# A change to a kernel

A Trainium2 kernel in raw Bass. Each change is traced through the code before it is run; then its result is given, and at the end why.

## The inputs

From the reference program:

~~~python
kernel_name = 'mk_xattn_ffn_d1_seqx_r4_190d19'
~~~

The reference program's inputs, by name, type and shape:

~~~text
x: float32 [16, 256, 256]
ctx_1024: float32 [16, 256, 256]
L0_xattn_Wq: float32 [256, 16, 64]
L0_xattn_bq: float32 [16, 64]
L0_xattn_Wk: float32 [256, 16, 64]
L0_xattn_bk: float32 [16, 64]
L0_xattn_Wv: float32 [256, 16, 64]
L0_xattn_bv: float32 [16, 64]
L0_xattn_Wo: float32 [16, 64, 256]
L0_xattn_bo: float32 [256]
L0_ffn_wq: float32 [256, 256]
L0_ffn_bq: float32 [256]
L0_ffn_wk: float32 [256, 256]
L0_ffn_bk: float32 [256]
L0_ffn_wv: float32 [256, 256]
L0_ffn_bv: float32 [256]
L0_ffn_wo: float32 [256, 256]
L0_ffn_bo: float32 [256]
L0_ffn_ln1_g: float32 [256]
L0_ffn_ln1_b: float32 [256]
L0_ffn_ln2_g: float32 [256]
L0_ffn_ln2_b: float32 [256]
L0_ffn_wr: float32 [256, 8]
L0_ffn_w1: float32 [8, 256, 1024]
L0_ffn_b1: float32 [8, 1024]
L0_ffn_w2: float32 [8, 1024, 256]
L0_ffn_b2: float32 [8, 256]
~~~

## The kernel

This version passes the check below. Parts that the changes do not touch are left out, as marked.

~~~python
from contextlib import ExitStack
import concourse.bass as bass
from concourse import mybir
F32 = mybir.dt.float32
F32R = mybir.dt.float32r
BF16 = mybir.dt.bfloat16
I32 = mybir.dt.int32
U32 = mybir.dt.uint32
ALU = mybir.AluOpType
ACT = mybir.ActivationFunctionType
AX_X = mybir.AxisListType.X
P = 128
# ... lines 13 to 15 left out
def xattn_moe(nc, x, ctx, Wq, bq, Wk, bk, Wv, bv, Wo, bo, swq, sbq, swk, sbk, swv, sbv, swo, sbo,
              g1, b1n, g2, b2n, wr, w1, b1, w2, b2, out):
    B, S, D = x.shape
    _, H, HD = Wq.shape
    E, _, F = w1.shape
    T = B * S
    C = -(-T // 4)
    KD, TT = D // P, S // P
    HT = H * HD // P
    SD = D // H
    GX, GY = H // 2, H // 4
    FT = F // P
# ... lines 28 to 36 stand in the diff
    whole = ExitStack()
    with whole:
        def sem(name):
            return whole.enter_context(nc.semaphore(name))
        def psum(name):
            return whole.enter_context(nc.psum_tensor(name, [P, 512], F32))
        def keep(name, shape, dt=F32):
            return whole.enter_context(nc.sbuf_tensor(name, shape, dt))
# ... lines 45 to 47 left out
        Dn = [psum(f"dense{k}") for k in range(2)]
        ident = keep("ident", [P, P])
# ... lines 50 to 52 left out
        desc = keep("desc", [P, E])
        g2c, b2c = keep("g2c", [P, KD]), keep("b2c", [P, KD])
        part_a = ExitStack()
        def sa(name, shape, dt=F32):
            return part_a.enter_context(nc.sbuf_tensor(name, shape, dt))
        def pair(name, shape):
            return sa(name + "_hi", shape, F32R), sa(name + "_lo", shape, F32R)
        Wqs, Wks, Wvs = (pair(n, [P, KD, H * HD]) for n in ("Wq", "Wk", "Wv"))
        Wos = pair("Wo", [P, HT, D])
        swqs, swks, swvs, swos = (pair(n, [P, KD, D]) for n in ("swq", "swk", "swv", "swo"))
# ... lines 63 to 76 left out
        OY = sa("self_out_T", [P, 2, S])
        O2 = sa("O2", [P, TT, D])
        tf = sa("affine_T", [P, KD, S])
        xt, ct, tn, xb, z, zk, xk, n2 = (sa(n, [P, TT, D]) for n in
                                         ("xt", "ct", "tn", "xb", "z", "zk", "xk", "n2"))
        bo_r, sbo_r = sa("bo_r", [P, D]), sa("sbo_r", [P, D])
# ... lines 83 to 85 left out
        wrs = sa("wrs", [P, KD, E])
        NX = P // 2 + HT
        nm = sa("neg_max", [P, TT, NX])
        nmy = sa("self_neg_max", [P, TT, H])
# ... lines 90 to 95 stand in the diff
        rcx, rcy = sa("rcx", [P, TT * 2]), sa("rcy", [P, TT * 4])
        st = sa("ln_st", [P, TT, 6])
        zs, xs = ((st, sa(f"mv_{n}", [P, TT, 2]), rs) for n, rs in (("z_n1", rs_zn), ("x_n2", rs_xn)))
        stats = {"z": zs, "n1": zs, "x": xs, "n2": xs}
        R = sa("route", [P, TT, 16])
        mr = sa("masked_ranks", [P, TT, 2, E])
        eq, m1 = mr[:, 0, :, :], mr[:, 1, :, :]
        L2 = sa("L2", [P, TT, E])
        M = sa("masks", [P, TT, 2, E], BF16)
        slot, oob = L2[:, :, 0:2], L2[:, :, 2:4]
        slot_u = sa("slot_u", [P, TT, 2], U32)
        tok_i = sa("tok_i", [P, TT], I32)
        part_a.close()
        part_c = ExitStack()
        def sc(name, shape, dt=F32):
            return part_c.enter_context(nc.sbuf_tensor(name, shape, dt))
        w1s, w2s = sc("w1s", [P, KD, F]), sc("w2s", [P, FT, D])
        W1 = [(sc(f"W1h{k}", [P, KD, F], F32R), sc(f"W1l{k}", [P, KD, F], F32R)) for k in range(2)]
        W2 = [(sc(f"W2h{k}", [P, FT, D], F32R), sc(f"W2l{k}", [P, FT, D], F32R)) for k in range(2)]
        b1e = [sc(f"b1e{k}", [P, FT]) for k in range(2)]
        b2e = [sc(f"b2e{k}", [P, D]) for k in range(2)]
        Xg = [sc(f"Xg{k}", [P, 2, D]) for k in range(2)]
        XTf = sc("XTf", [P, KD, 256])
        XT = [(sc(f"XTh{k}", [P, KD, 256], F32R), sc(f"XTl{k}", [P, KD, 256], F32R)) for k in range(2)]
# ... lines 120 to 126 stand in the diff
        tabs, tabf = sc("tabs", [NI, 2, P], I32), sc("tabf", [NI, 2, P])
# ... lines 128 to 147 stand in the diff
        rs_link = {n: sem(f"rs_link_{n}") for n in ("x", "z", "n1", "n2")}
        bn_link = {n: sem(f"bn_link_{n}") for n in ("x", "z", "n1", "n2")}
        ln_done = {n: sem(f"ln_{n}") for n in ("x", "z", "n1", "n2")}
        dense_full, dense_hi, dense_free = ([sem(f"dense{k}_{n}") for k in range(2)] for n in ("full", "hi", "free"))
        scoresT_full, scoresT_exp = ([sem(f"scoresT{k}_{n}") for k in range(2)] for n in ("full", "exp"))
        scores_full, scores_free = ([sem(f"scores{k}_{n}") for k in range(2)] for n in ("full", "free"))
# ... lines 154 to 159 left out
        st_base, st_n2, st_r = sem("st_base"), sem("st_n2"), sem("st_r")
# ... lines 161 to 173 left out
        wo_stage = O[:, :, :].rearrange("p a b -> p (a b)").rearrange("p (t n) -> p t n", n=D)
        def by_row(w):
            return w.rearrange("(k p) n -> p k n", p=P)
        weight_parts = [
# ... lines 178 to 185 left out
            ((xk[:, :, :], by_row(swv)), split(xk[:, :, :], [m[:, :, :] for m in swvs])),
# ... lines 187 to 190 left out
        def first(b, n=1):
            return isinstance(b, int) and b < n
        def hold(eng, s, value):
            eng.wait_ge(s, value)
            if not isinstance(value, int):
                eng.nop(nofuse=True)
# ... lines 197 to 205 left out
        LOOP, LOOP_END = 4, B - 3
# ... lines 207 to 291 left out
        def pe_qk(pe, i, kind, n):
# ... lines 293 to 296 left out
            if n == 0:
                pe.wait_ge(*is_free("T0" if kind == "q" else "T1", i))
                if first(b):
                    pe.wait_ge(w_lo, 1 if kind == "q" else 2)
# ... lines 301 to 327 left out
        def pe_Y1(pe, i, t):
# ... lines 329 to 336 left out
            for q in range(TT):
                for s in range(2):
                    rows = slice(64 * s, 64 * s + 3 * SD)
# ... lines 340 to 381 left out
        def pe_Y2(pe, i, u):
# ... lines 383 to 390 left out
            for j in range(2):
                for s in range(2):
                    rows = slice(64 * s, 64 * s + 3 * SD + 1)
# ... lines 394 to 491 left out
        def pe_P3aT(pe, i):
# ... lines 493 to 497 left out
            pe_transpose_in(pe, O2, dense("P3aT")).then_inc(dense_full[dbank["P3aT"]], 1)
# ... lines 499 to 514 left out
        def pe_logits(pe, i):
# ... lines 516 to 519 left out
            for t in range(TT):
                for k in range(KD):
                    last = pe.matmul(dense("logits")[:, t * E:(t + 1) * E], tf[:, k, t * P:(t + 1) * P], wrs[:, k, :],
# ... lines 523 to 539 left out
        def pe_biases(pe):
# ... lines 541 to 543 left out
            for t in range(HT):
                pe.matmul(Op[1][:, 0:D], bvc[:, t:t + 1].to_broadcast([P, P]), wo_stage[:, t, :],
                          start=t == 0, stop=t == HT - 1)
            for t in range(KD):
                last = pe.matmul(Op[1][:, D:2 * D], sbvc[:, t:t + 1].to_broadcast([P, P]), n2[:, t, :],
                                 start=t == 0, stop=t == KD - 1)
            last.then_inc(bias_full, 1)
        cnt_full, idsT_full = sem("cnt_full"), sem("idsT_full")
        xt_hi, pool_link, vx_ones, pool_b2, ld_tab2 = (sem(n) for n in (
            "xt_hi", "pool_link", "vx_ones", "pool_b2", "ld_tab2"))
        ld_b1, ld_b2 = [sem(f"ld_b1_{k}") for k in range(2)], [sem(f"ld_b2_{k}") for k in range(2)]
        cx_full, m1_full, m2_full = sem("cx_full"), sem("m1_full"), sem("m2_full")
        xt_ready, relu_done, h_hi, h_ready, y_ready = (sem(n) for n in (
# ... lines 557 to 573 stand in the diff
            body(0)
            with eng.Fori(1, NG // 8 - 1) as j:
                body(j)
            body(NG // 8 - 1)
        def c_T(pe, j, k):
# ... lines 579 to 582 left out
            if not (first(j) and k == 0):
                pe.wait_ge(xtf_ready, g)
            for q in range(2):
                for d in range(KD):
                    last = pe.transpose(bank(TB)[:, d, q * P:(q + 1) * P], Xg[r][:, q, d * P:(d + 1) * P], ident[:, :])
            last.then_inc(cx_full, 1)
        def c_M1(pe, j, k):
# ... lines 590 to 593 left out
            for c in range(4):
                if not (first(j) and k == 0):
# ... lines 596 to 602 left out
        def c_M2(pe, j, k):
            g, e2, r = j * 8 + k, (k // 4) % 2, k % 2
            pe.wait_ge(h_ready, g * 4 + 4)
            if not (first(j) and k < 2):
                pe.wait_ge(y_ready, g - 1)
# ... lines 608 to 613 left out
        def _(pe):
# ... lines 615 to 732 left out
            iterations(pe, body)
            for k in range(2):
                pe.wait_ge(dense_free[k], D_USE[k].total())
# ... lines 736 to 742 stand in the diff
                    if k < 7 or not (isinstance(j, int) and j == NG // 8 - 1):
                        c_T(pe, j, k + 1) if k < 7 else c_T(pe, j + 1, 0)
                    c_M1(pe, j, k)
                    if k or not first(j):
                        c_M2(pe, j, k - 1)
            groups(pe, body_c)
            c_M2(pe, NG // 8 - 1, 7)
        @blk.scalar
        def _(act):
            def split_hi(tensors):
                for n in tensors:
                    act.wait_ge(ld_w[n], 16)
                    for src, h, _ in weight_parts[n][1]:
                        last = act.activation(h, src, ACT.Copy)
                    last.then_inc(w_hi, 1)
            def T(i, n):
                b, job = i + 1, f"T{n}"
# ... lines 760 to 763 left out
            def qk(i, kind, n):
                b, job = i + 1, f"{kind}{n}"
# ... lines 766 to 768 left out
                dst, bias = (QT, bqc) if kind == "q" else (KT, bkc)
# ... lines 770 to 791 left out
            def x_exp(i, p):
                if not has(i):
                    return
                for s in range(2):
                    act.wait_ge(scoresT_full[s], ST_USE.upto(f"X{p}", i))
                    wait_some(act, x2_av, i * H + 2 * p - 1 + s if not first(i) or p else 0)
# ... lines 798 to 806 left out
            def y_out_T(i, g):
# ... lines 808 to 814 left out
                act.activation(OY[:, g % 2, :], Op[1][:, 0:S], ACT.Copy).then_inc(oy_out, 1)
# ... lines 816 to 969 left out
            act.wait_ge(ids_ready, 1)
# ... lines 971 to 975 left out
            act.activation(bb[2][:, :], bb[2][:, :], ACT.Exp).then_inc(exb, 1)
# ... lines 977 to 985 left out
        def _(dve):
# ... lines 987 to 989 left out
            dve.tensor_tensor(pick_x[:, :], ident[:, 0:HT], ident[:, 64:64 + HT], ALU.add).then_inc(consts, 1)
# ... lines 991 to 996 left out
            def ln_stats(n, src, b):
                st, mv, _ = stats[n]
# ... lines 999 to 1005 left out
            def ln_apply(n, src, dst, b):
                _, mv, rs = stats[n]
# ... lines 1008 to 1080 left out
            def xnorm(i, g):
# ... lines 1082 to 1089 left out
                dve.tensor_tensor(O[:, :, g * 2 * HD:(g + 1) * 2 * HD].rearrange("p q (a c) -> p q a c", a=2),
                                  o[:, :, :, 0:HD], r.unsqueeze(3).to_broadcast([P, TT, 2, HD]),
                                  ALU.mult).then_inc(xo_norm, 1)
            def ynorm(i, g):
# ... lines 1094 to 1104 left out
                dve.tensor_tensor(O2[:, :, g * 4 * SD:(g + 1) * 4 * SD].rearrange("p q (a c) -> p q a c", a=4),
                                  o[:, :, :, 0:SD], r.unsqueeze(3).to_broadcast([P, TT, 4, SD]),
                                  ALU.mult).then_inc(dense_free[dbank[job]], 1)
# ... lines 1108 to 1153 left out
            def over(ap, n=TT):
                return ap.unsqueeze(2).to_broadcast([P, n, E])
            def router(b, part):
# ... lines 1157 to 1159 left out
                L = R[:, :, 0:E]
                if part == 0:
                    dve.wait_ge(*is_full("logits", b + 3))
                    if not first(b):
                        dve.wait_ge(st_r, b * 16)
                    dve.tensor_copy(R[:, :, 0:E], dense("logits")[:, 0:TT * E].rearrange("p (t e) -> p t e", e=E))\
# ... lines 1166 to 1169 left out
                    link(dve.tensor_tensor(m1[:, :, :], eq[:, :, :], each(desc[:, :]), ALU.mult))
                elif part == 1:
                    link(dve.tensor_reduce(R[:, :, 10], m1[:, :, :], AX_X, ALU.max))
                    link(dve.tensor_tensor(m1[:, :, :], each(desc[:, :]), over(R[:, :, 10]), ALU.is_equal))
                    link(dve.scalar_tensor_tensor(L2[:, :, :], m1[:, :, :], -3.0e38, L, ALU.mult, ALU.add))
                elif part == 2:
                    link(dve.tensor_reduce(R[:, :, 13], L2[:, :, :], AX_X, ALU.max))
                    link(dve.tensor_tensor(eq[:, :, :], L2[:, :, :], over(R[:, :, 13]), ALU.is_equal))
                    link(dve.tensor_tensor(L2[:, :, :], eq[:, :, :], each(desc[:, :]), ALU.mult))
# ... lines 1179 to 1183 left out
            def ranks(b, part):
# ... lines 1185 to 1187 left out
                if part == 0:
                    dve.wait_ge(*is_full("ranks", b + 3))
                    dve.wait_ge(masks_ready, b + 1)
                    dve.tensor_tensor(mr[:, :, :, :], dense("ranks")[:, 0:32].rearrange("p (t a e) -> p t a e", t=TT, a=2),
                                      M[:, :, :, :], ALU.mult).then_inc(dense_free[dbank["ranks"]], 1)
                    link(dve.tensor_tensor(macc[:, :], macc[:, :], M[:, 0, :, :].rearrange("p a e -> p (a e)"),
                                           ALU.add))
                    dve.tensor_tensor(macc[:, :], macc[:, :], M[:, 1, :, :].rearrange("p a e -> p (a e)"), ALU.add)\
                       .then_inc(macc_ready, 1)
                    dve.wait_ge(*is_free("ranks", b + 3))
                    link(dve.tensor_reduce(R[:, :, 8:10], mr[:, :, :, :], AX_X, ALU.add))
                elif part == 1:
                    link(dve.tensor_scalar(slot[:, :, :], R[:, :, 10:12], -float(C), float(E * C), ALU.mult, ALU.add))
                    link(dve.tensor_tensor(slot[:, :, 0], slot[:, :, 0], R[:, :, 8], ALU.add))
                    link(dve.scalar_tensor_tensor(slot[:, :, 1], slot[:, :, 1], float(C - 1), R[:, :, 9],
                                                  ALU.add, ALU.subtract))
                else:
                    link(dve.tensor_scalar(oob[:, :, :], R[:, :, 8:10], float(C), FAR, ALU.is_ge, ALU.mult))
                    link(dve.tensor_tensor(slot[:, :, :], slot[:, :, :], oob[:, :, :], ALU.add))
                    if not first(b):
                        dve.wait_ge(scattered, b * 64)
                    link(dve.tensor_copy(tok_i[:, :], tok_f[:, :]))
                    link(dve.tensor_scalar(tok_f[:, :], tok_f[:, :], float(S), None, ALU.add))
# ... lines 1211 to 1213 left out
            lnx_apply(0)
            split_lo([0])
            T_lo(-1, 0)
            T_lo(-1, 1)
            split_lo([1])
            dve.wait_ge(ld_small, 16 * SMALL)
            for s in zeroed:
                dve.wait_ge(s, 16)
            lnx_stats(1)
            qk_lo(-1, "q", 0)
            qk_lo(-1, "k", 0)
            lnx_apply(1)
# ... lines 1226 to 1240 left out
            def body(i):
                lnz_stats(i - 1)
                T_lo(i, 0)
                if first(i):
                    split_lo([3])
                    dve.wait_ge(bias_full, 1)
                    dve.tensor_tensor(bo_r[:, :], Op[1][:, 0:D], bo_r[:, :], ALU.add)
                    dve.tensor_tensor(sbo_r[:, :], Op[1][:, D:2 * D], sbo_r[:, :], ALU.add).then_inc(bias_ready, 1)
# ... lines 1249 to 1268 left out
                if first(i):
# ... lines 1270 to 1317 left out
            link(dve.tensor_copy(cnt[:, :], Dn[1][:, 0:16]))
            link(dve.tensor_copy(tabf[:, :, :], tabs[:, :, :]))
            link(dve.tensor_scalar(spos_i[:, :], spos_i[:, :], C - 1, None, ALU.bitwise_and))
            link(dve.tensor_copy(spos[:, :], spos_i[:, :]))
            link(dve.tensor_tensor(own_e[:, :], own_e[:, :], cnt[0:NI, 0:E], ALU.mult))
            link(dve.tensor_reduce(cnt_own[:, :], own_e[:, :], AX_X, ALU.add))
# ... lines 1324 to 1332 stand in the diff
                r1, r2, f1, f2, v1, v2 = (Rv[:, :, c] for c in range(8, 14))
                dve.tensor_tensor(ex[:, :, :], Rv[:, :, 0:E], over(v1, NT), ALU.subtract).then_inc(exb_in, 1)
                dve.tensor_tensor(bb[2][:, :], v2, v1, ALU.subtract).then_inc(exb_in, 1)
                dve.wait_ge(exb, 2)
                link(dve.tensor_reduce(bb[0][:, :], ex[:, :, :], AX_X, ALU.add))
                link(dve.reciprocal(bb[1][:, :], bb[0][:, :]))
                link(dve.tensor_tensor(bb[2][:, :], bb[2][:, :], bb[1][:, :], ALU.mult))
                link(dve.tensor_tensor(ex[:, :, :], each(desc[:, :], NT), over(f2, NT), ALU.is_equal))
                link(dve.tensor_tensor(ex[:, :, :], ex[:, :, :], each(cnt[:, 0:E], NT), ALU.mult))
                link(dve.tensor_reduce(bb[3][:, :], ex[:, :, :], AX_X, ALU.add))
                link(dve.tensor_tensor(bb[3][:, :], bb[3][:, :], r2, ALU.add))
                link(dve.scalar_tensor_tensor(bb[4][:, :], r1, float(C), bb[1][:, :], ALU.is_lt, ALU.mult))
                link(dve.scalar_tensor_tensor(bb[5][:, :], bb[3][:, :], float(C), bb[2][:, :], ALU.is_lt, ALU.mult))
# ... lines 1346 to 1359 stand in the diff
                dve.wait_ge(we_hi, e * 2 + 1)
                dve.tensor_tensor(W1[e2][1][:, :, :], w1s[:, :, :], f32(W1[e2][0][:, :, :]),
                                  ALU.subtract).then_inc(we_lo, 1)
                dve.wait_ge(we_hi, e * 2 + 2)
                dve.tensor_tensor(W2[e2][1][:, :, :], w2s[:, :, :], f32(W2[e2][0][:, :, :]),
                                  ALU.subtract).then_inc(we_lo, 1)
            def xt_split(j, k):
                g, r = j * 8 + k, k % 2
                dve.wait_ge(xtf_ready, g + 1)
                if not (first(j) and k < 2):
# ... lines 1370 to 1372 left out
                dve.tensor_tensor(XT[r][1][:, :, :], XTf[:, :, :], f32(XT[r][0][:, :, :]),
                                  ALU.subtract).then_inc(xt_ready, 1)
            def hid_lo(j, k):
                g = j * 8 + k
                for c in range(4):
                    dve.wait_ge(h_hi, g * 4 + c + 1)
                    o = slice(2 * c, 2 * c + 2)
                    dve.tensor_tensor(HT_[k % 2][1][:, o, :], hid[c % 2][:, :, :], f32(HT_[k % 2][0][:, o, :]),
                                      ALU.subtract).then_inc(h_ready, 1)
            def y_out(j, k):
# ... lines 1383 to 1393 stand in the diff
            def body_c(j):
                for k in range(8):
                    if k % 4 == 1 and not (k == 5 and isinstance(j, int) and j == NG // 8 - 1):
                        weights(j * 2 + k // 4 + 1, 1 - k // 4)
                    if k < 7 or not (isinstance(j, int) and j == NG // 8 - 1):
                        xt_split(j, k + 1) if k < 7 else xt_split(j + 1, 0)
                    hid_lo(j, k)
                    if k or not first(j):
# ... lines 1402 to 1418 stand in the diff
            def link(ins):
                n[0] += 1
                ins.then_inc(pool_link, 1)
                hold(pool, pool_link, n[0])
            link(pool.memset(ident[:, :], 0.0))
            link(pool.affine_select(out=ident[:, :], in_=ident[:, :], compare_op=ALU.not_equal, fill=1.0, base=0,
                                    pattern=[[-1, P]], channel_multiplier=1))
            pool.memset(neghalf[:, :], -0.5).then_inc(pool_consts, 1)
            pool.wait_ge(pool_consts, 1)
            def rsqrt(name, b):
                _, mv, rs = stats[name]
                hold(pool, mv_done[name], b + 1)
                pool.tensor_scalar(rs[:, :], mv[:, :, 1], EPS, None, ALU.add).then_inc(rs_link[name], 1)
                hold(pool, rs_link[name], b + 1)
                pool.tensor_tensor(rs[:, :], rs[:, :], neghalf[:, :], ALU.pow).then_inc(rs_done[name], 1)
            def both(ap):
                return ap[:, :].unsqueeze(1).to_broadcast([P, TT, D])
            rsqrt("x", 0)
            link(pool.memset(upper[:, :], 1.0))
            link(pool.affine_select(out=upper[:, :], in_=upper[:, :], compare_op=ALU.is_gt, fill=0.0, base=0,
                                    pattern=[[1, P]], channel_multiplier=-1))
# ... lines 1440 to 1442 left out
            few = nm[:, 0, 0:E].bitcast(I32)
            link(pool.iota(few, pattern=[[-1, E]], base=E, channel_multiplier=0))
            link(pool.tensor_copy(desc[:, :], few))
            link(pool.memset(nm[:, :, :], 0.0))
# ... lines 1447 to 1452 stand in the diff
            pool.wait_ge(w_lo, 2)
            pool.memset(Vx[:, :, :, HD:HD + 1], 1.0).then_inc(vx_ones, 1)
            pool.wait_ge(ld_small, 16 * SMALL)
            def scatter(b):
                if not has(b):
                    return
                hold(pool, slots_ready, b + 1)
                if first(b):
                    for s in zeroed:
                        hold(pool, s, 16)
                for t in range(TT):
                    for a in range(2):
                        pool.indirect_dma_start(slot_d[a], bass.IndirectOffsetOnAxis(slot_u[:, t, a:a + 1], 0),
                                                tok_i[:, t:t + 1], None, bounds_check=E * C - 1,
                                                oob_is_err=False).then_inc(scattered, 16)
            def xb_bias(b):
                if not has(b):
                    return
                hold(pool, ld_r, b * 16 + 16)
                if first(b):
                    hold(pool, bias_ready, 1)
                pool.tensor_tensor(xb[:, :, :], xb[:, :, :], both(bo_r), ALU.add).then_inc(xb_ready, 1)
            def base(b):
                if not has(b):
                    return
                hold(pool, is_free("P3am", b + 2)[0], is_free("P3am", b + 2)[1])
                hold(pool, xk_ready, b + 1)
                pool.tensor_tensor(xk[:, :, :], zk[:, :, :], xk[:, :, :], ALU.add).then_inc(base_ready, 1)
            def keep_copies(b):
                if not has(b):
                    return
                hold(pool, ln_done["z"], b + 1)
                if not first(b):
                    hold(pool, st_base, b * 16)
                pool.tensor_copy(xk[:, :, :], xb[:, :, :]).then_inc(xk_ready, 1)
                if not first(b):
                    hold(pool, ln_done["n2"], b)
                pool.tensor_tensor(zk[:, :, :], z[:, :, :], both(sbo_r), ALU.add).then_inc(zk_ready, 1)
            def body(i):
# ... lines 1492 to 1494 left out
                base(i - 2)
# ... lines 1496 to 1500 left out
            hold(pool, ld_tab, 16)
            pool.iota(spos_i[:, :], pattern=[[1, P]], base=0, channel_multiplier=P).then_inc(pool_b, 1)
            pool.memset(own_e[:, :], 1.0).then_inc(pool_b2, 1)
            hold(pool, pool_b2, 1)
            pool.affine_select(out=own_e[:, :], in_=own_e[:, :], compare_op=ALU.is_ge, fill=0.0, base=0,
                               pattern=[[-(C // P), E]], channel_multiplier=1).then_inc(pool_b2, 1)
# ... lines 1507 to 1543 stand in the diff
                sp.dma_start(dst, src, allow_slow_non_contiguous=True).then_inc(ld_small, 16)
                count[0] += 1
            count = [0]
            def rows(a, b):
                return a[b, :, :].rearrange("(t p) d -> p t d", p=P) if isinstance(b, int) else \
                    a[bass.ds(b, 1), :, :].rearrange("a (t p) d -> p (a t) d", p=P)
            def tokens(a, b):
                return rows(a.rearrange("(b s) d -> b s d", s=S), b)
            def load_x(b):
                sp.dma_start(xt[:, :, :], rows(x, b)).then_inc(ld_x, 16)
            def load_c(b):
                sp.dma_start(ct[:, :, :], rows(ctx, b)).then_inc(ld_c, 16)
            def load_r(b):
                sp.dma_start(xb[:, :, :], rows(x, b)).then_inc(ld_r, 16)
            load_x(0)
            load_c(0)
            def load_weights(tensors):
                for n in tensors:
                    if n == 3:
                        sp.wait_ge(w_lo, 1)
                    (dst, src), _ = weight_parts[n]
# ... lines 1565 to 1574 left out
            small(wrs[:, :, :], wr.rearrange("(k p) e -> p k e", p=P))
            assert count[0] == SMALL, count[0]
            load_weights([2])
# ... lines 1578 to 1586 stand in the diff
                    return
                sp.wait_ge(scores_free[0], S_USE[0].upto("negy", i))
                for s in range(2):
                    sp.dma_start(SQ[64 * s + 3 * SD:64 * s + 3 * SD + 1, :, :].bitcast(F32),
                                 my[s * HT:(s + 1) * HT, :]).then_inc(shift_placed, 16)
            def store_qk(i):
                if not has(i - 1):
                    return
                for n, (job, pt, order) in enumerate((("P2q", q_parts, (0, 1, 0)), ("P2k", k_parts, (0, 0, 1)))):
# ... lines 1596 to 1600 left out
            def place_qk(i, t):
# ... lines 1602 to 1607 left out
                for n, dst in enumerate((SQ, SK)):
# ... lines 1609 to 1613 left out
            def body(i):
# ... lines 1615 to 1621 left out
                if has(i - 3):
                    sp.wait_ge(slots_ready, i - 2)
                    sp.dma_start(route_d[i - 3] if isinstance(i, int) else
                                 route_d[bass.ds(i - 3, 1), :, :].rearrange("a p c -> (a p) c"),
# ... lines 1626 to 1632 stand in the diff
                if has(i - 2):
                    sp.wait_ge(ln_done["n2"], i - 1)
                    sp.dma_start(tokens(n2_d, i - 2), n2[:, :, :]).then_inc(st_n2, 16)
# ... lines 1636 to 1641 left out
            for s in (st_base, st_n2, st_r):
                sp.wait_ge(s, B * 16)
            sp.wait_ge(scattered, B * 64)
            sp.wait_ge(cnt_full, 1)
            for a in range(2):
                sp.dma_start(tabs[:, a, :], slot_d[a].rearrange("(n p) a -> n (p a)", p=P))\
# ... lines 1648 to 1650 left out
            def at(a, e, pattern):
                return a[bass.ds(e, 1)].rearrange(pattern, p=P) if not isinstance(e, int) else \
                    a[e:e + 1].rearrange(pattern, p=P)
            def load_expert(e, e2):
                if not first(e):
                    sp.wait_ge(we_lo, e * 2 - 1)
                sp.dma_start(w1s[:, :, :], at(w1, e, "a (k p) f -> p (a k) f")).then_inc(ld_w1, 16)
                if not first(e):
                    sp.wait_ge(we_lo, e * 2)
                sp.dma_start(w2s[:, :, :], at(w2, e, "a (f p) d -> p (a f) d")).then_inc(ld_w2, 16)
                if not first(e, 2):
                    sp.wait_ge(y_ready, (e - 1) * 4)
                sp.dma_start(b1e[e2][:, :], at(b1, e, "a (f p) -> p (a f)"), allow_slow_non_contiguous=True)\
                    .then_inc(ld_b1[e2], 16)
# ... lines 1665 to 1699 stand in the diff
        'L0_ffn_w1', 'L0_ffn_b1', 'L0_ffn_w2', 'L0_ffn_b2']
def kernel(**inputs):
    import numpy as np
# ... lines 1703 to 1705 left out
    arrays, args = {}, []
    for name in _INS:
        a = np.ascontiguousarray(inputs[name])
# ... lines 1709 to 1715 stand in the diff
~~~

## The check

Each version is built for the chip and then run in the instruction-level simulator with its race detector on. The run must end, and the outputs must be finite and agree with the reference within bounds. A version can fail by a data race, a semaphore race, a deadlock, NaN or inf, wrong values, a read of memory that it has not written, or a refusal by the build. The simulator fills memory that was never written with NaN and refuses most reads of bytes that still belong to an earlier tile.

## Change 1, to the kernel above

~~~diff
--- before.py
+++ after.py
@@ -28,9 +28,9 @@
     XS, YS = float(HD) ** -0.5, float(SD) ** -0.5
     KEEP = 0.8
     assert S == 256 and D == 256 and HD == 64 and SD == 16 and H == 16 and E == 8 and C == 1024
-    base_d = nc.dram_tensor("base_rows", (T, D), F32).ap()
+    SPARE = 64
     n2_d = nc.dram_tensor("n2_rows", (T, D), F32).ap()
-    y_d = nc.dram_tensor("y_rows", (E * C, D), F32).ap()
+    gates_d = nc.dram_tensor("gate_rows", (T * 2, 1), F32).ap()
     route_d = nc.dram_tensor("route_rows", (B, P, TT * 16), F32).ap()
     qk_d = [nc.dram_tensor(f"self_{n}_rows", (H, 3, SD, S), F32).ap() for n in "qk"]
     slot_d = [nc.dram_tensor(f"slot_tokens_{j}", (E * C, 1), I32).ap() for j in range(2)]
@@ -90,6 +90,7 @@
         bvc, sbvc = nmy[:, 0, 0:HT], nmy[:, 0, HT:HT + KD]
         mT = sa("neg_max_T", [P, S], F32R)
         my = OY[:, 1, :]
+        spare_ids = OY[:, 0, 0:E * C // P].bitcast(I32)
         pick_x = sa("pick_x", [P, HT], F32R)
         by_tile = sa("by_tile", [P, 4, TT])
         neghalf, tok_f, rs_zn, rs_xn = (by_tile[:, k, :] for k in range(4))
@@ -120,7 +121,8 @@
         hid = [sc(f"hid{k}", [P, 2, 256]) for k in range(2)]
         HT_ = [(sc(f"Hh{k}", [P, FT, 256], F32R), sc(f"Hl{k}", [P, FT, 256], F32R)) for k in range(2)]
         ys = [sc(f"ys{k}", [P, 2, D]) for k in range(2)]
-        gi = [sc(f"gi{k}", [P, 2], U32) for k in range(2)]
+        idx = [sc(f"idx{k}", [P, 2, 3], U32) for k in range(4)]
+        slot_gate = [sc(f"slot_gate{k}", [P, 2]) for k in range(4)]
         NT = T // P
         Ra = sc("route_all", [P, B, TT, 16])
         NI = E * C // P
@@ -128,20 +130,18 @@
         spos_i, spos = sc("spos_i", [NI, P], I32), sc("spos", [NI, P])
         own_e, cnt_own = sc("own_e", [NI, E]), sc("cnt_own", [NI, 1])
         cnt = sc("cnt", [P, 2 * E])
-        ids_u = sc("ids_u", [P, NI], U32)
+        ids_all = sc("ids_all", [P, NI, 3], U32)
+        ids_2 = sc("ids_2", [P, NI])
         ex = sc("ex", [P, NT, E])
-        bb = [sc(f"bb{k}", [P, NT]) for k in range(9)]
-        gidx = [sc(f"gidx{j}", [P, NT], U32) for j in range(2)]
-        gate = [sc(f"gate{j}", [P, NT]) for j in range(2)]
-        UD = 8
-        ya = [[sc(f"ya{j}_{k}", [P, UD, D]) for k in range(2)] for j in range(2)]
-        ba = [sc(f"ba{k}", [P, UD, D]) for k in range(2)]
+        bb = [sc(f"bb{k}", [P, NT]) for k in range(8)]
+        gate = sc("gate", [P, NT, 2])
         part_c.close()
         ld_w = [sem(f"ld_wt{k}") for k in range(8)]
         ld_small, ld_x, ld_c, ld_r = sem("ld_small"), sem("ld_x"), sem("ld_c"), sem("ld_r")
         w_hi, w_lo = sem("w_hi"), sem("w_lo")
         pool_consts, pool_rest, consts = sem("pool_consts"), sem("pool_rest"), sem("consts")
-        zeroed = [sem("table0_zeroed"), sem("table1_zeroed")]
+        zeroed = [sem("table0_zeroed"), sem("table1_spare")]
+        spare_zeroed = sem("spare_zeroed")
         bias_full, bias_ready = sem("bias_full"), sem("bias_ready")
         mv_done = {n: sem(f"mv_{n}") for n in ("x", "z", "n1", "n2")}
         rs_done = {n: sem(f"rs_{n}") for n in ("x", "z", "n1", "n2")}
@@ -557,17 +557,16 @@
             "xt_ready", "relu_done", "h_hi", "h_ready", "y_ready"))
         xtf_ready = sem("xtf_ready")
         gath = [[sem(f"gathered{k}_{q}") for q in range(2)] for k in range(2)]
-        gi_ready = sem("gi_ready")
+        idx_copied = sem("idx_copied")
+        gates_stored, y_sum = sem("gates_stored"), sem("y_sum")
+        gate_gathered = [[sem(f"gate_gathered{k}_{q}") for q in range(2)] for k in range(2)]
         ld_w1, ld_w2 = sem("ld_w1"), sem("ld_w2")
         we_hi, we_lo = sem("we_hi"), sem("we_lo")
-        st_y = [sem(f"st_y{k}") for k in range(2)]
+        y_added = [sem(f"y_added{k}") for k in range(2)]
         b_link, ids_sel, ids_ready, pool_b = sem("b_link"), sem("ids_sel"), sem("ids_ready"), sem("pool_b")
         ld_route, ld_tab = sem("ld_route"), sem("ld_tab")
         exb_in, exb = sem("exb_in"), sem("exb")
         gates_ready = sem("gates_ready")
-        rows_gathered = [sem(f"rows_gathered{k}") for k in range(UD)]
-        ld_base, st_out = [sem(f"ld_base{k}") for k in range(2)], [sem(f"st_out{k}") for k in range(2)]
-        comb_mid, comb = sem("comb_mid"), sem("comb")
         NG = E * C // 256
         TB, MB, YB = Sp[0], [Sp[1], Sn[0], Sn[1], Op[0]], [Op[1], Dn[0]]
         def groups(eng, body):
@@ -736,7 +735,8 @@
             pe.wait_ge(macc_ready, B + 1)
             pe.matmul(Dn[1][:, 0:16], ones_b[:, :], macc[:, :], start=True, stop=True).then_inc(cnt_full, 1)
             pe.wait_ge(ids_sel, 1)
-            pe.transpose(Dn[0][:, 0:NI], tabf[:, 0, :], ident[0:NI, 0:NI]).then_inc(idsT_full, 1)
+            pe.transpose(Dn[0][:, 0:NI], tabf[:, 0, :], ident[0:NI, 0:NI])
+            pe.transpose(Dn[0][:, NI:2 * NI], tabf[:, 1, :], ident[0:NI, 0:NI]).then_inc(idsT_full, 1)
             c_T(pe, 0, 0)
             def body_c(j):
                 for k in range(8):
@@ -1324,9 +1324,13 @@
             link(dve.tensor_scalar(spos[:, :], spos[:, :], cnt_own[:, 0:1], None, ALU.is_lt))
             link(dve.tensor_tensor(tabf[:, 0, :], tabf[:, 0, :], tabf[:, 1, :], ALU.subtract))
             link(dve.tensor_tensor(tabf[:, 0, :], tabf[:, 0, :], spos[:, :], ALU.mult))
-            dve.tensor_tensor(tabf[:, 0, :], tabf[:, 0, :], tabf[:, 1, :], ALU.add).then_inc(ids_sel, 1)
+            link(dve.tensor_tensor(tabf[:, 0, :], tabf[:, 0, :], tabf[:, 1, :], ALU.add))
+            dve.tensor_scalar(tabf[:, 1, :], spos[:, :], -1.0, 1.0, ALU.mult, ALU.add).then_inc(ids_sel, 1)
             dve.wait_ge(idsT_full, 1)
-            dve.tensor_copy(ids_u[:, :], Dn[0][:, 0:NI]).then_inc(ids_ready, 1)
+            dve.tensor_scalar(ids_all[:, :, 0], Dn[0][:, 0:NI], float(T - 1), None, ALU.min)
+            link(dve.tensor_scalar(ids_2[:, :], Dn[0][:, 0:NI], float(T - 1), 2.0, ALU.min, ALU.mult))
+            dve.tensor_copy(ids_all[:, :, 2], Dn[0][:, 0:NI])
+            dve.tensor_tensor(ids_all[:, :, 1], ids_2[:, :], Dn[0][:, NI:2 * NI], ALU.add).then_inc(ids_ready, 1)
             def gates():
                 dve.wait_ge(ld_route, 16)
                 Rv = Ra[:, :, :, :].rearrange("p b t c -> p (b t) c")
@@ -1346,14 +1350,9 @@
                 link(dve.tensor_tensor(bb[6][:, :], bb[4][:, :], bb[5][:, :], ALU.add))
                 link(dve.tensor_scalar(bb[6][:, :], bb[6][:, :], FLT_EPS, None, ALU.max))
                 link(dve.reciprocal(bb[7][:, :], bb[6][:, :]))
-                link(dve.scalar_tensor_tensor(gate[0][:, :], bb[4][:, :], KEEP, bb[7][:, :], ALU.mult, ALU.mult))
-                link(dve.scalar_tensor_tensor(gate[1][:, :], bb[5][:, :], KEEP, bb[7][:, :], ALU.mult, ALU.mult))
-                link(dve.tensor_scalar(bb[8][:, :], r1, float(C - 1), float(E * C), ALU.min, ALU.add))
-                link(dve.scalar_tensor_tensor(bb[8][:, :], f1, -float(C), bb[8][:, :], ALU.mult, ALU.add))
-                link(dve.tensor_copy(gidx[0][:, :], bb[8][:, :]))
-                link(dve.tensor_scalar(bb[0][:, :], r2, float(C - 1), float(E * C + C - 1), ALU.min, ALU.subtract))
-                link(dve.scalar_tensor_tensor(bb[0][:, :], f2, float(C), bb[0][:, :], ALU.mult, ALU.add))
-                dve.tensor_scalar(gidx[1][:, :], bb[0][:, :], -1.0, None, ALU.mult).then_inc(gates_ready, 1)
+                dve.scalar_tensor_tensor(gate[:, :, 0], bb[4][:, :], KEEP, bb[7][:, :], ALU.mult, ALU.mult)
+                dve.scalar_tensor_tensor(gate[:, :, 1], bb[5][:, :], KEEP, bb[7][:, :], ALU.mult, ALU.mult)\
+                   .then_inc(gates_ready, 1)
                 link.per = link.n
                 link.done()
             def weights(e, e2):
@@ -1383,11 +1382,16 @@
                 g, r, e2 = j * 8 + k, k % 2, (k // 4) % 2
                 dve.wait_ge(m2_full, g + 1)
                 if not (first(j) and k < 2):
-                    dve.wait_ge(st_y[r], (j * 4 + (k - r) // 2) * 16)
+                    dve.wait_ge(y_added[r], (j * 4 + (k - r) // 2) * 32)
                 if k % 4 == 0:
                     dve.wait_ge(ld_b2[e2], (j + (k // 8)) * 16 + 16)
                 dve.tensor_tensor(ys[r][:, :, :], bank(YB[r]), b2e[e2][:, :].unsqueeze(1).to_broadcast([P, 2, D]),
-                                  ALU.add).then_inc(y_ready, 1)
+                                  ALU.add).then_inc(y_sum, 1)
+                dve.wait_ge(y_sum, g + 1)
+                for q in range(2):
+                    dve.wait_ge(gate_gathered[r][q], (j * 4 + (k - r) // 2) * 16 + 16)
+                    last = dve.tensor_scalar(ys[r][:, q, :], ys[r][:, q, :], slot_gate[k % 4][:, q:q + 1], None, ALU.mult)
+                last.then_inc(y_ready, 1)
             weights(0, 0)
             xt_split(0, 0)
             gates()
@@ -1402,17 +1406,6 @@
                         y_out(j, k - 1)
             groups(dve, body_c)
             y_out(NG // 8 - 1, 7)
-            for n in range(NT // UD):
-                dve.wait_ge(ld_base[n % 2], 16 * (n // 2 + 1))
-                for k in range(UD):
-                    dve.wait_ge(rows_gathered[k], 32 * (n + 1))
-                    c = n * UD + k
-                    for j in range(2):
-                        if j:
-                            dve.wait_ge(comb_mid, c + 1)
-                        dve.scalar_tensor_tensor(ba[n % 2][:, k, :], ya[j][n % 2][:, k, :], gate[j][:, c:c + 1],
-                                                 ba[n % 2][:, k, :], ALU.mult, ALU.add)\
-                           .then_inc((comb_mid, comb)[j], 1)
         @blk.gpsimd
         def _(pool):
             n = [0]
@@ -1447,6 +1440,8 @@
             link(pool.memset(mT[:, :].bitcast(F32), 0.0))
             link(pool.iota(tok_i[:, :], pattern=[[P, TT]], base=0, channel_multiplier=1))
             link(pool.tensor_copy(tok_f[:, :], tok_i[:, :]))
+            link(pool.memset(O2[:, :, :], 0.0))
+            link(pool.iota(spare_ids, pattern=[[1, E * C // P]], base=T, channel_multiplier=0))
             for s in range(2):
                 link(pool.memset(SK[64 * s + 32:64 * s + 64, :, :].bitcast(F32), 1.0))
             pool.memset(R[:, :, :], 0.0).then_inc(pool_rest, 1)
@@ -1507,37 +1502,50 @@
             hold(pool, pool_b2, 2)
             pool.affine_select(out=own_e[:, :], in_=own_e[:, :], compare_op=ALU.is_ge, fill=0.0, base=C // P - 1,
                                pattern=[[C // P, E]], channel_multiplier=-1).then_inc(pool_b, 2)
-            def gather(j, k):
+            def gather_x(j, k):
                 g, r = j * 8 + k, k % 2
                 if not (first(j) and k < 2):
                     hold(pool, cx_full, g - 1)
-                pool.tensor_copy(gi[r][:, :], ids_u[:, bass.ds(j * 16 + 2 * k, 2)]).then_inc(gi_ready, 1)
-                hold(pool, gi_ready, g + 1)
+                pool.tensor_copy(idx[k % 4][:, :, :], ids_all[:, bass.ds(j * 16 + 2 * k, 2), :]).then_inc(idx_copied, 1)
+                hold(pool, idx_copied, g + 1)
                 for q in range(2):
-                    pool.indirect_dma_start(Xg[r][:, q, :], None, n2_d, bass.IndirectOffsetOnAxis(gi[r][:, q:q + 1], 0),
+                    pool.indirect_dma_start(Xg[r][:, q, :], None, n2_d,
+                                            bass.IndirectOffsetOnAxis(idx[k % 4][:, q, 0:1], 0),
                                             bounds_check=T - 1, oob_is_err=False).then_inc(gath[r][q], 16)
+            def gather_gate(j, k):
+                for q in range(2):
+                    pool.indirect_dma_start(slot_gate[k % 4][:, q:q + 1], None, gates_d,
+                                            bass.IndirectOffsetOnAxis(idx[k % 4][:, q, 1:2], 0),
+                                            bounds_check=2 * T - 1, oob_is_err=False).then_inc(gate_gathered[k % 2][q], 16)
+            def add_y(j, k):
+                g, r = j * 8 + k, k % 2
+                hold(pool, y_ready, g + 1)
+                if not (first(j) and k == 0):
+                    hold(pool, y_added[1 - r], (j * 4 + (k + r - 1) // 2 + 1 - r) * 32)
+                for q in range(2):
+                    pool.indirect_dma_start(out, bass.IndirectOffsetOnAxis(idx[k % 4][:, q, 2:3], 0), ys[r][:, q, :], None,
+                                            compute_op=ALU.add).then_inc(y_added[r], 16)
             hold(pool, ids_ready, 1)
-            gather(0, 0)
-            gather(0, 1)
+            gather_x(0, 0)
+            gather_x(0, 1)
+            hold(pool, gates_stored, 16)
+            hold(pool, spare_zeroed, 16)
+            hold(pool, st_base, B * 16)
             def body_c(j):
                 for k in range(8):
                     if k < 6:
-                        gather(j, k + 2)
+                        gather_x(j, k + 2)
                     elif not (isinstance(j, int) and j == NG // 8 - 1):
-                        gather(j + 1, k - 6)
+                        gather_x(j + 1, k - 6)
+                    gather_gate(j, k)
+                    if k:
+                        add_y(j, k - 1)
+                    elif not first(j):
+                        add_y(j - 1, 7)
             groups(pool, body_c)
-            for s in st_y:
-                hold(pool, s, NG // 2 * 16)
-            hold(pool, gates_ready, 1)
-            for n in range(NT // UD):
-                for k in range(UD):
-                    if n:
-                        pool.wait_ge(comb, (n - 1) * UD + k + 1)
-                    for j in range(2):
-                        pool.indirect_dma_start(ya[j][n % 2][:, k, :], None, y_d,
-                                                bass.IndirectOffsetOnAxis(gidx[j][:, n * UD + k:n * UD + k + 1], 0),
-                                                bounds_check=E * C - 1, oob_is_err=False)\
-                            .then_inc(rows_gathered[k], 16)
+            add_y(NG // 8 - 1, 7)
+            for k in range(2):
+                hold(pool, y_added[k], NG // 2 * 32)
         @blk.sync
         def _(sp):
             def small(dst, src):
@@ -1578,9 +1586,9 @@
             sp.wait_ge(ln_done["x"], 1)
             load_x(1)
             sp.wait_ge(pool_rest, 1)
-            for a in range(2):
-                sp.dma_start(slot_d[a].rearrange("(p c) a -> p (c a)", p=P),
-                             nm[:, 0, 0:E * C // P].bitcast(I32)).then_inc(zeroed[a], 16)
+            for a, ids in enumerate((nm[:, 0, 0:E * C // P].bitcast(I32), spare_ids)):
+                sp.dma_start(slot_d[a].rearrange("(p c) a -> p (c a)", p=P), ids).then_inc(zeroed[a], 16)
+            sp.dma_start(out[T:T + SPARE, :], O2[0:SPARE, 0, :]).then_inc(spare_zeroed, 16)
             load_weights(range(3, 8))
             def place_shifts(i):
                 if not has(i - 2):
@@ -1626,7 +1634,7 @@
                                  R[:, :, :].rearrange("p t c -> p (t c)")).then_inc(st_r, 16)
                 if has(i - 2):
                     sp.wait_ge(base_ready, i - 1)
-                    sp.dma_start(tokens(base_d, i - 2), xk[:, :, :]).then_inc(st_base, 16)
+                    sp.dma_start(tokens(out[0:T, :], i - 2), xk[:, :, :]).then_inc(st_base, 16)
                 if has(i + 3):
                     sp.wait_ge(ln_done["x"], i + 3)
                     load_x(i + 3)
@@ -1665,35 +1673,18 @@
                 sp.dma_start(b2e[e2][:, :], (b2[e] if isinstance(e, int) else
                                              b2[bass.ds(e, 1), :].rearrange("a d -> (a d)")).partition_broadcast(P))\
                     .then_inc(ld_b2[e2], 16)
-            def store_y(j, k):
-                g, r = j * 8 + k, k % 2
-                sp.wait_ge(y_ready, g + 1)
-                yv = y_d.rearrange("(g q p) d -> g p q d", q=2, p=P)
-                sp.dma_start(yv[bass.ds(g, 1)].rearrange("a p q d -> p (a q) d") if not isinstance(g, int) else yv[g],
-                             ys[r][:, :, :]).then_inc(st_y[r], 16)
             load_expert(0, 0)
             load_expert(1, 1)
+            sp.wait_ge(gates_ready, 1)
+            sp.dma_start(gates_d.rearrange("(c p j) a -> p c (j a)", p=P, j=2), gate[:, :, :],
+                         allow_slow_non_contiguous=True).then_inc(gates_stored, 16)
             def body_c(j):
                 for k in range(8):
-                    store_y(j, k)
                     if k % 4 == 2 and not (isinstance(j, int) and j == NG // 8 - 1):
                         load_expert(j * 2 + 2 + k // 4, k // 4)
             groups(sp, body_c)
-            def tiles(a, n):
-                return a.rearrange("(i k p) d -> i p k d", k=UD, p=P)[n]
-            def load_base(n):
-                sp.dma_start(ba[n % 2][:, :, :], tiles(base_d, n)).then_inc(ld_base[n % 2], 16)
-            load_base(0)
-            load_base(1)
-            for n in range(NT // UD):
-                sp.wait_ge(comb, (n + 1) * UD)
-                sp.dma_start(tiles(out.rearrange("b s d -> (b s) d"), n), ba[n % 2][:, :, :])\
-                    .then_inc(st_out[n % 2], 16)
-                if n + 2 < NT // UD:
-                    sp.wait_ge(st_out[n % 2], 16 * (n // 2 + 1))
-                    load_base(n + 2)
             for k in range(2):
-                sp.wait_ge(st_out[k], 16 * (NT // UD // 2))
+                sp.wait_ge(y_added[k], NG // 2 * 32)
 _INS = ['x', 'ctx_1024', 'L0_xattn_Wq', 'L0_xattn_bq', 'L0_xattn_Wk', 'L0_xattn_bk', 'L0_xattn_Wv', 'L0_xattn_bv',
         'L0_xattn_Wo', 'L0_xattn_bo', 'L0_ffn_wq', 'L0_ffn_bq', 'L0_ffn_wk', 'L0_ffn_bk', 'L0_ffn_wv', 'L0_ffn_bv',
         'L0_ffn_wo', 'L0_ffn_bo', 'L0_ffn_ln1_g', 'L0_ffn_ln1_b', 'L0_ffn_ln2_g', 'L0_ffn_ln2_b', 'L0_ffn_wr',
@@ -1709,7 +1700,8 @@
         arrays[f"in_{name}"] = a
         args.append(nc.dram_tensor(f"in_{name}", a.shape, mybir.dt.from_np(a.dtype), kind="ExternalInput").ap())
     shape = arrays["in_x"].shape
-    out = nc.dram_tensor("out_rows", shape, F32, kind="ExternalOutput").ap()
+    rows = shape[0] * shape[1]
+    out = nc.dram_tensor("out_rows", (rows + 64, shape[2]), F32, kind="ExternalOutput").ap()
     xattn_moe(nc, *args, out)
     r = run_bass_kernel_spmd(nc, [arrays], core_ids=[0])
-    return r.results[0]["out_rows"]
+    return r.results[0]["out_rows"][:rows].reshape(shape)
~~~

### Trace

1. The diff, hunk by hunk.
 - DRAM: `base_d` and `y_d` go, `gates_d` (T*2, 1) comes, `SPARE = 64`.
 - `spare_ids` is a view of `OY[:, 0, 0:64]`.
 - Phase C tiles: `gi` gives way to `idx` (four of [P,2,3]) and `slot_gate` (four of [P,2]); `ids_all` and `ids_2` come; `gate` is one [P,NT,2]; `ya`, `ba`, `gidx` and `bb[8]` go.
 - Semaphores: `spare_zeroed`, `idx_copied`, `gates_stored`, `y_sum`, `gate_gathered`, `y_added`; the combine semaphores go.
 - PE: a second transpose into `Dn[0][:, NI:2*NI]`.
 - DVE: ids, gates, `y_out`; the combine loop goes.
 - Pool: memset of `O2`, iota of `spare_ids`, `gather_x`, `gather_gate`, `add_y`.
 - SP: spare table, zero rows, base stored into `out`, gates stored; `store_y` and the output loop go.
 - Host: `out` has rows + 64 rows, sliced on return.

2. Sizes. C = 1024, so T is 4096 with B = 16 and S = 256. E*C = 8192, NG = 32, NI = 64, NT = 32. Phase C loses four `ya` tiles and two `ba` tiles of 8 KiB per partition each and gains under 2 KiB, so no space question arises.

3. Index values. `desc` is E-e, so the first choice takes slot C*e+rank and the second takes C*e+C-1-rank. `tabf[:, 0]` holds the first token where `spos` is 1 and the second otherwise. `1 - spos` selects the gate column. `ids_2` + that column is 2*token + j, and `gates_d.rearrange("(c p j) a -> p c (j a)")` stores token c*128+p, column j, at the same place. An empty slot holds T + c with c in 0..63: the gather is clamped by `min` with T-1, and the add goes to a spare row. These close as correct.

4. DVE and PE chain. The write of `tabf[:, 0, :]` is now linked before `tabf[:, 1, :]` is overwritten; `ids_sel` rises on the last. Both transposes land in disjoint columns of one bank and nothing accumulates. `ids_2` is linked before its read. In `gates`, `bb[7]` is linked before both gate writes. Closed.

5. Gates path. `gates_ready` reaches 1, SP stores and raises `gates_stored` to 16, Pool holds 16 before any `gather_gate`. `slot_gate[k % 4]` is rewritten at trip k after `add_y(k-2)` held `y_ready`, so `y_out(k-4)` is past. Closed.

6. `y_out` waits. For k = 2, `y_added[0]` must reach 32, which is group 0's two adds. `y_sum` orders the bias add before the in-place multiply. `gate_gathered[r][q]` at k = 2 needs 32, the second gather on that semaphore. Closed. Deadlock: `gather_gate(j, k)` comes before `add_y(j, k-1)`, and DVE needs only gates already issued. Closed.

7. `spare_ids`. Pool writes it before `pool_rest`, SP reads after it, and DVE waits for both `zeroed` semaphores before its later work. `my` is the other half of `OY`. Closed as far as the printed lines go.

8. `O2`. Pool zeroes it before `pool_rest`; SP issues `sp.dma_start(out[T:T + SPARE, :], O2[0:SPARE, 0, :]).then_inc(spare_zeroed, 16)`. Later `ynorm` writes `O2` on DVE. Does DVE wait for that read? DVE waits only for `zeroed`, and the only wait on `spare_zeroed` is `hold(pool, spare_zeroed, 16)`, in phase C. Later weight loads on the SP queue do complete before `ynorm`. The Trainium skill's DMA page says completion is not FIFO per issuing engine, though a semaphore write lands after earlier writes of its own SDMA engine. With both transfers spread over 16 engines the later count may in effect cover the earlier one; no explicit wait does. This stays an open WAR hazard on `O2`.

9. Order of adds. `hold(pool, y_added[1 - r], (j * 4 + (k + r - 1) // 2 + 1 - r) * 32)`. For k = 2: (1)//2 + 1 = 1, so 32 on `y_added[1]`, group 1's add. For k = 1: 1//2 + 0 = 0, so the value is 0 in j = 0, and group 0's add is not awaited. For k = 3 the value is 32, again only group 0, not group 2. Do groups 0 and 1 share rows? Four groups make one expert and a token occurs once per expert, so real rows are distinct. At k = 4, `y_added[1]` needs 64 (groups 1 and 3) and `y_ready` implies `y_added[0]` at 64 (groups 0 and 2), so the expert boundary is ordered. Real rows are safe. Spare rows T + slot%64 can coincide between tiles if an expert has a gap above 64; lost adds there never reach the returned rows, but they are unordered accumulates on the same bytes.

10. `idx` reuse. `gather_x(m)` writes `idx[m % 4]` in trip m-2; `add_y(m)` reads column 2 of it in trip m+1; `gather_x(m+4)` rewrites it at the start of trip m+2. Take m = 0, j = 0. Trip 1 ends with `add_y(0, 0)`: it holds `y_ready` at 1 and issues two indirect DMAs with `idx[0][:, q, 2:3]`. Trip 2 begins with `gather_x(0, 4)`: it holds `cx_full` at 3, then runs `pool.tensor_copy(idx[0][:, :, :], ...)`.

11. Does any wait between them cover the DMAs? `cx_full` at 3 means that `c_T` of group 2 is done; PE runs that in body 1, before `c_M1` of group 1, and it never waits for `y_added`. The wait that covers group 0's adds on `y_added[0]` is in `y_out` of group 2, much later, and Pool sees it through `y_ready` at 3 in `add_y(0, 2)` of trip 3. By step 9, even `add_y(0, 1)` in trip 2 waits for 0, and it follows the copy anyway.

12. A middle trip: k = 6 issues `gather_x(j + 1, 0)` into `idx[0]` straight after trip 5's `add_y(j, 4)` used `idx[0]`. The same hole appears in each steady trip. The old `gi[r]` did not have it: `cx_full` at g-1 meant that the gather which used `gi[r]` had completed, since the transpose read its rows. Now a second reader, the add, uses the same tile after that point.

13. Could Pool's own order save it? The descriptors are generated on Q7 cores 0 and 1, while each core copies its own 16 partitions. The Trainium skill's GPSIMD page says that consecutive Pool instructions are no barrier between the cores, so issue order does not protect the index read. If the check dated the index read at the issue, this would not show; nothing printed establishes that.

14. Remaining places. `st_base` is held at B*16 before the first add, so the base rows in `out` precede the adds. Both ends hold `y_added` at 16*32 = 512: 16 groups per parity, two DMAs of 16 each. Bounds: ids reach at most T+63, inside rows + 64. Closed.

15. Weighing. The surest fault is the overwrite of `idx[k % 4]` while the add four groups earlier may still be reading it; it recurs throughout phase C. The unawaited read of `O2` comes earlier in the run, and the spare-row adds are weaker. None has an explicit wait between its accesses, so the forecast is a data race; a pass is possible if queue order and issue-time index reads are credited.

Verdict before the run: it fails with a data race (chance of passing: 30 in 100).

### Result

The version failed with a data race.

~~~text
RaceCondition: Single-core race (core 0)
WRITE(idx0) without proper synchronization with prior op READ(idx0) that updates y_added0 to 16, but this WRITE only waited on y_added0 >= 0.
Prior Instruction I-15332 :  PL DMACopy out=[dt.float32@out_rows_set:[[256, 4160], [1, 256]]] in=[dt.float32@ys0_set:[[512, 128], [1, 256]], dt.uint32@idx0_set+2:[[6, 128], [1, 1]], R[Pool_last_index_15330]] queue=qPoolDynamic mode=Copy oob_is_err=True cce_op=AluOpType.add single_packet=False ant_dge_precooked=False  update:S[y_added0]+=16
Current Instruction I-15337 :  PL TensorCopy wait:S[cx_full]>=3 out=[dt.uint32@idx0_set:[[6, 128], [1, 6]]] in=[dt.uint32@ids_all_set+24:[[192, 128], [1, 6]]]  update:S[idx_copied]++1
~~~

## Trying a fix

Steps 10 to 12 found this fault. `I-15332` is the first add of `add_y(0, 0)`, reading `idx0` and raising `y_added0` to 16; `I-15337`, the copy of `gather_x(0, 4)`, waits only for `cx_full` at 3. A repair must await both adds of group g-4, so 32 per same-parity group, before that copy.

~~~diff
--- before.py
+++ after.py
@@ -1507,4 +1507,6 @@
                 if not (first(j) and k < 2):
                     hold(pool, cx_full, g - 1)
+                if not (first(j) and k < 4):
+                    hold(pool, y_added[r], (j * 4 + (k - r) // 2 - 1) * 32)
                 pool.tensor_copy(idx[k % 4][:, :, :], ids_all[:, bass.ds(j * 16 + 2 * k, 2), :]).then_inc(idx_copied, 1)
                 hold(pool, idx_copied, g + 1)
~~~

For g = 4 the hold asks 32 on `y_added[0]`, both adds of group 0; for j = 1, k = 0 it asks 96, groups 0, 2 and 4. Every counted add was issued at least one trip earlier and waits for nothing further, so no deadlock arises. No tile or semaphore is added. The remaining risk is a second fault later in phase C, such as the shared spare rows of two adds, or wrong values; a pass is more likely. Chance of passing: 76 in 100.

The patched version stopped with an error in the simulator.

~~~text
ValueError: indirect scatter repeats destination indices within one instruction (index: positions) {4127: [31, 95], 4128: [32, 96], 4129: [33, 97], 4130: [34, 98]} … with compute_op=add: trn2 combines the initial value with ONE of those positions' data, not all of them; destination indices must be unique within an indirect DMA
~~~

### A second try, on top of the first

The `idx0` race no longer shows; the run reaches a second fault that it hid. An add holds 4127 at positions 31 and 95, 4128 at 32 and 96, and so on; the list is cut. With T = 4096 these are T+31, T+32: spare rows. `spare_ids` holds T + c for c in 0..63, and the table stores it for slot p*64+c, so a 128-slot tile names a row twice where both slots are empty. A repair must give unique rows per DMA. The adds of q = 0 and q = 1 are also unordered, hence 256 rows, T + slot % 256, distinct over a group. `add_y` at odd k awaits (k+r-1)//2 groups, one short; (k+r)//2 orders the groups at the tail too, where no gather hold stands.

~~~diff
--- before.py
+++ after.py
@@ -29,5 +29,5 @@
     KEEP = 0.8
     assert S == 256 and D == 256 and HD == 64 and SD == 16 and H == 16 and E == 8 and C == 1024
-    SPARE = 64
+    SPARE = 256
     n2_d = nc.dram_tensor("n2_rows", (T, D), F32).ap()
     gates_d = nc.dram_tensor("gate_rows", (T * 2, 1), F32).ap()
@@ -91,5 +91,5 @@
         mT = sa("neg_max_T", [P, S], F32R)
         my = OY[:, 1, :]
-        spare_ids = OY[:, 0, 0:E * C // P].bitcast(I32)
+        spare_ids = OY[0:E * C // SPARE, 0, 0:SPARE].bitcast(I32)
         pick_x = sa("pick_x", [P, HT], F32R)
         by_tile = sa("by_tile", [P, 4, TT])
@@ -1442,5 +1442,5 @@
             link(pool.tensor_copy(tok_f[:, :], tok_i[:, :]))
             link(pool.memset(O2[:, :, :], 0.0))
-            link(pool.iota(spare_ids, pattern=[[1, E * C // P]], base=T, channel_multiplier=0))
+            link(pool.iota(spare_ids, pattern=[[1, SPARE]], base=T, channel_multiplier=0))
             for s in range(2):
                 link(pool.memset(SK[64 * s + 32:64 * s + 64, :, :].bitcast(F32), 1.0))
@@ -1524,5 +1524,5 @@
                 hold(pool, y_ready, g + 1)
                 if not (first(j) and k == 0):
-                    hold(pool, y_added[1 - r], (j * 4 + (k + r - 1) // 2 + 1 - r) * 32)
+                    hold(pool, y_added[1 - r], (j * 4 + (k + r) // 2) * 32)
                 for q in range(2):
                     pool.indirect_dma_start(out, bass.IndirectOffsetOnAxis(idx[k % 4][:, q, 2:3], 0), ys[r][:, q, :], None,
@@ -1590,6 +1590,7 @@
             sp.wait_ge(pool_rest, 1)
             for a, ids in enumerate((nm[:, 0, 0:E * C // P].bitcast(I32), spare_ids)):
-                sp.dma_start(slot_d[a].rearrange("(p c) a -> p (c a)", p=P), ids).then_inc(zeroed[a], 16)
-            sp.dma_start(out[T:T + SPARE, :], O2[0:SPARE, 0, :]).then_inc(spare_zeroed, 16)
+                sp.dma_start(slot_d[a].rearrange("(p c) a -> p (c a)", p=(P, E * C // SPARE)[a]),
+                             ids).then_inc(zeroed[a], 16)
+            sp.dma_start(out[T:T + SPARE, :].rearrange("(t p) d -> p t d", p=P), O2[:, :, :]).then_inc(spare_zeroed, 16)
             load_weights(range(3, 8))
             def place_shifts(i):
@@ -1704,5 +1705,5 @@
     shape = arrays["in_x"].shape
     rows = shape[0] * shape[1]
-    out = nc.dram_tensor("out_rows", (rows + 64, shape[2]), F32, kind="ExternalOutput").ap()
+    out = nc.dram_tensor("out_rows", (rows + 256, shape[2]), F32, kind="ExternalOutput").ap()
     xattn_moe(nc, *args, out)
     r = run_bass_kernel_spmd(nc, [arrays], core_ids=[0])
~~~

The table is now written as 32 partitions of 256 ids, so slot p*256+c gets T+c and both tiles of a group have distinct spare rows. The largest id is T+255, inside the longer `out`, and all 256 rows are zeroed from `O2`. The longer hold at odd k counts only adds already issued, so no deadlock. New risks are the larger reads of `OY` and `O2`, the latter still without a direct wait, and values not yet compared; a pass is likely. Chance of passing: 80 in 100.

The patched version passed the check.

The `idx0` race is gone after the first patch, and the second passes; not run on a chip. The `gather_x` hold and the spare table cure both reported faults. The hold gives up the overlap of a group's copy and row gather with the adds four groups earlier. The wider table, the odd-k hold and the separation of a group's two adds were tested only together. `O2` still lacks a printed wait by DVE on `spare_zeroed`. The second try calls both reads larger, but only that of `O2` grew, from 64 rows to 256; `OY` is read for 8192 ids as before, now in 32 partitions of 256 instead of 128 of 64.

## Why change 1 failed

The rule that decides the race comes from the message: an indirect DMA holds its index tile until its semaphore counts. Before the change the index tile fed only the row gather, and `cx_full` proved that gather done, because the transposes read its rows; the add is a new and later reader.

A second rule decides the fault behind it: in-bounds destination indices must be unique within one indirect DMA that adds. The Trainium skill's page on DMA says the same of a scatter, since one writer's addend lands and the others are lost. Before the change the results of all slots, empty ones included, went to `y_d` by plain stores with one row per slot, so no row was named twice. The losses here fall on spare rows, which the host cuts off with `[:rows]`, but the check refuses the instruction.

On a chip harm from the `idx` rewrite is possible but not settled: consecutive Pool instructions are no barrier between Q7 cores, and cores 0-1 build the descriptors.

The trace in hindsight. The forecast of a data race was right. Steps 10 and 11 decided it, and their recounted trips hold. The result settles step 13's doubt: the check does not end the index read at issue.

Step 3 closes the spare rows as correct, and step 9 is too narrow: it says that spare rows "can coincide between tiles", but T + slot%64 also repeats inside one 128-row DMA. That the rows are never returned did not help, because the check refuses such an add.

Step 9's counts hold: 0 at k=1 and 32 at k=3. The patched version asks for (k + r) // 2 times 32 there, so 32 and 64, which orders the adds of successive groups. The two adds of one group still have no wait between them, but their spare rows now differ.

Step 8's `O2` read is covered by no printed DVE wait on `spare_zeroed` in the patched version either. That version passed, and the point rests partly on left-out lines.

To carry over. When an index tile gains a second indirect DMA that reads it later, check that the tile's next write is ordered after that DMA's own completion, and not only after the first reader's. When the DMA scatters, and above all when it adds, check also that its in-bounds destination rows are distinct within the instruction, rows that are thrown away later included.
